# Vector engine's part of the expert tile loop: weight copies issued one unit at a time, the row combine split in two around them

A Trainium2 kernel in raw Bass, reviewed for correctness before it was run.

## The reference

~~~python
import numpy as np
import jax
import jax.numpy as jnp
def _softmax(x, axis=-1):
    return jax.nn.softmax(x, axis=axis)
def _gelu(x):
    return jax.nn.gelu(x, approximate=True)
def _silu(x):
    return jax.nn.silu(x)
def _sigmoid(x):
    return jax.nn.sigmoid(x)
def _layernorm(x, axis=-1, eps=1e-05):
    m = jnp.mean(x, axis=axis, keepdims=True)
    v = jnp.var(x, axis=axis, keepdims=True)
    return (x - m) / jnp.sqrt(v + eps)
def _scatter_add(tgt, idx, src, axis=0):
    return tgt.at[idx].add(src)
def _segment_sum(src, seg, n):
    return jax.ops.segment_sum(src, seg, n)
kernel_name = 'mk_adj_ffn_d1_adj_r2_343eee'
def setup_inputs(seed: int=0):
    np.random.seed(seed)
    _w = jnp.asarray
    def _rec_inputs():
        import jax
        import jax.numpy as jnp
        _gk = jax.random.key(seed)
        x = -8.015e-05 + 0.9999 * jax.random.normal(jax.random.fold_in(_gk, 1), (128, 128, 128), jnp.float32)
        _a = jax.random.bernoulli(jax.random.fold_in(_gk, 2), 0.03125, (128, 128, 128))
        _a = jnp.logical_or(_a, jnp.swapaxes(_a, -1, -2))
        _a = jnp.logical_or(_a, jnp.eye(128, dtype=bool))
        _af = _a.astype(jnp.float32)
        _af = _af * jax.random.uniform(jax.random.fold_in(_gk, 3), (128, 128, 128), jnp.float32, 0.05, 0.999837)
        adj = _af
        return (x, adj)
    x, adj = _rec_inputs()
    def _L0_gnn_setup():
        import jax, jax.numpy as jnp
        import numpy as np
        GROUPS = [list(range(25)), [0, 1, 2, 3, 4, 5, 6, 7, 8], [0, 9, 10, 11, 12, 13, 14], [6, 7, 8, 12, 13, 14], [3, 4, 5, 9, 10, 11]]
        B, N, D_IN, D_HID = (4096, 25, 128, 256)
        def _graph_conv(x, adj, W, b):
            n = adj.shape[-1]
            A = adj + jnp.eye(n, dtype=adj.dtype)
            deg = jnp.sum(A, axis=-1)
            deg_safe = jnp.where(deg == 0, 1.0, deg)
            dinv = jnp.where(deg == 0, 0.0, deg_safe ** (-0.5))
            norm_adj = dinv[:, :, None] * A * dinv[:, None, :]
            support = jnp.einsum('bnd,de->bne', x, W)
            out = jnp.einsum('bnm,bme->bne', norm_adj, support) + b
            return jax.nn.relu(out)
        key = jax.random.key(seed)
        ks = jax.random.split(key, 7)
        s1 = float(np.sqrt(6.0 / (D_IN + D_HID)))
        s2 = float(np.sqrt(6.0 / (D_HID + D_IN)))
        return {'x': jax.random.normal(ks[0], (B, N, D_IN), dtype=jnp.float32), 'adj': jax.random.uniform(ks[1], (B, N, N), dtype=jnp.float32), 'W1': jax.random.uniform(ks[2], (5, D_IN, D_HID), jnp.float32, -s1, s1), 'b1': jnp.zeros((5, D_HID), dtype=jnp.float32), 'W2': jax.random.uniform(ks[3], (5, D_HID, D_IN), jnp.float32, -s2, s2), 'b2': jnp.zeros((5, D_IN), dtype=jnp.float32), 'fusion_w': jnp.ones((5,), dtype=jnp.float32)}
    _L0_gnn_all = _L0_gnn_setup()
    _L0_gnn_in = {k: v for k, v in _L0_gnn_all.items() if k in ('W1', 'b1', 'W2', 'b2', 'fusion_w')}
    del _L0_gnn_all
    def _L0_ffn_setup():
        import jax, jax.numpy as jnp
        import numpy as np
        TOP_K = 2
        LN_EPS = 1e-05
        key = jax.random.key(seed)
        ks = jax.random.split(key, 8)
        B, S, D, E, H = (16, 512, 128, 8, 512)
        x = jax.random.normal(ks[0], (B, S, D), dtype=jnp.float32)
        Wr = jax.random.normal(ks[1], (D, E), dtype=jnp.float32) * 0.1
        br = jnp.zeros((E,), dtype=jnp.float32)
        ln_g = jnp.ones((E, D), dtype=jnp.float32)
        ln_b = jnp.zeros((E, D), dtype=jnp.float32)
        W1 = jax.random.normal(ks[2], (E, D, H), dtype=jnp.float32) * (1.0 / np.sqrt(D))
        b1 = jnp.zeros((E, H), dtype=jnp.float32)
        W2 = jax.random.normal(ks[3], (E, H, D), dtype=jnp.float32) * (1.0 / np.sqrt(H))
        b2 = jnp.zeros((E, D), dtype=jnp.float32)
        return {'x': x, 'Wr': Wr, 'br': br, 'ln_g': ln_g, 'ln_b': ln_b, 'W1': W1, 'b1': b1, 'W2': W2, 'b2': b2}
    _L0_ffn_all = _L0_ffn_setup()
    _L0_ffn_in = {k: v for k, v in _L0_ffn_all.items() if k in ('Wr', 'br', 'ln_g', 'ln_b', 'W1', 'b1', 'W2', 'b2')}
    del _L0_ffn_all
    return {'x': x, 'adj': adj, 'L0_gnn_W1': _L0_gnn_in['W1'], 'L0_gnn_b1': _L0_gnn_in['b1'], 'L0_gnn_W2': _L0_gnn_in['W2'], 'L0_gnn_b2': _L0_gnn_in['b2'], 'L0_gnn_fusion_w': _L0_gnn_in['fusion_w'], 'L0_ffn_Wr': _L0_ffn_in['Wr'], 'L0_ffn_br': _L0_ffn_in['br'], 'L0_ffn_ln_g': _L0_ffn_in['ln_g'], 'L0_ffn_ln_b': _L0_ffn_in['ln_b'], 'L0_ffn_W1': _L0_ffn_in['W1'], 'L0_ffn_b1': _L0_ffn_in['b1'], 'L0_ffn_W2': _L0_ffn_in['W2'], 'L0_ffn_b2': _L0_ffn_in['b2']}
def reference(x, adj, L0_gnn_W1, L0_gnn_b1, L0_gnn_W2, L0_gnn_b2, L0_gnn_fusion_w, L0_ffn_Wr, L0_ffn_br, L0_ffn_ln_g, L0_ffn_ln_b, L0_ffn_W1, L0_ffn_b1, L0_ffn_W2, L0_ffn_b2):
    import jax
    import jax.numpy as jnp
    def _L0_gnn_ref(x, adj, W1, b1, W2, b2, fusion_w):
        import jax, jax.numpy as jnp
        import numpy as np
        GROUPS = [list(range(25)), [0, 1, 2, 3, 4, 5, 6, 7, 8], [0, 9, 10, 11, 12, 13, 14], [6, 7, 8, 12, 13, 14], [3, 4, 5, 9, 10, 11]]
        B, N, D_IN, D_HID = (4096, 25, 128, 256)
        def _graph_conv(x, adj, W, b):
            n = adj.shape[-1]
            A = adj + jnp.eye(n, dtype=adj.dtype)
            deg = jnp.sum(A, axis=-1)
            deg_safe = jnp.where(deg == 0, 1.0, deg)
            dinv = jnp.where(deg == 0, 0.0, deg_safe ** (-0.5))
            norm_adj = dinv[:, :, None] * A * dinv[:, None, :]
            support = jnp.einsum('bnd,de->bne', x, W)
            out = jnp.einsum('bnm,bme->bne', norm_adj, support) + b
            return jax.nn.relu(out)
        norm_w = jax.nn.softmax(fusion_w)
        fused = jnp.zeros_like(x)
        for g, idx_list in enumerate(GROUPS):
            idx = jnp.asarray(idx_list)
            x_g = x[:, idx, :]
            adj_g = adj[:, idx][:, :, idx]
            h = _graph_conv(x_g, adj_g, W1[g], b1[g])
            out_g = _graph_conv(h, adj_g, W2[g], b2[g])
            fused = fused.at[:, idx, :].add(norm_w[g] * out_g)
        return fused
    def _L0_ffn_ref(x, Wr, br, ln_g, ln_b, W1, b1, W2, b2):
        import jax, jax.numpy as jnp
        import numpy as np
        TOP_K = 2
        LN_EPS = 1e-05
        B, S, D = x.shape
        N = B * S
        xt = x.reshape(N, D)
        logits = xt @ Wr + br
        probs = jax.nn.softmax(logits, axis=-1)
        top_p, top_idx = jax.lax.top_k(probs, TOP_K)
        weights = top_p / top_p.sum(axis=-1, keepdims=True)
        mu = xt.mean(axis=-1, keepdims=True)
        var = ((xt - mu) ** 2).mean(axis=-1, keepdims=True)
        xn = (xt - mu) * jax.lax.rsqrt(var + LN_EPS)
        xe = xn[None, :, :] * ln_g[:, None, :] + ln_b[:, None, :]
        h = jax.nn.gelu(jnp.einsum('end,edh->enh', xe, W1) + b1[:, None, :], approximate=False)
        y = jnp.einsum('enh,ehd->end', h, W2) + b2[:, None, :]
        y_tok = jnp.transpose(y, (1, 0, 2))
        sel = jnp.take_along_axis(y_tok, top_idx[:, :, None], axis=1)
        out = (weights[:, :, None] * sel).sum(axis=1)
        return out.reshape(B, S, D)
    x = x + _L0_gnn_ref(_layernorm(x, axis=-1), adj, L0_gnn_W1, L0_gnn_b1, L0_gnn_W2, L0_gnn_b2, L0_gnn_fusion_w)
    x = x + _L0_ffn_ref(_layernorm(x, axis=-1), L0_ffn_Wr, L0_ffn_br, L0_ffn_ln_g, L0_ffn_ln_b, L0_ffn_W1, L0_ffn_b1, L0_ffn_W2, L0_ffn_b2)
    return x
_drawn_inputs = setup_inputs
def setup_inputs(seed=0):
    import zlib
    import numpy as np
    out = dict(_drawn_inputs(seed))
    spreads = {'L0_gnn_b1': (0.0, 0.45),
     'L0_gnn_b2': (0.0, 0.34),
     'L0_gnn_fusion_w': (1.0, 0.6),
     'L0_ffn_br': (0.0, 0.1),
     'L0_ffn_ln_g': (1.0, 0.2),
     'L0_ffn_ln_b': (0.0, 0.1),
     'L0_ffn_b1': (0.0, 0.1),
     'L0_ffn_b2': (0.0, 0.1)}
    factors = {}
    for name, (base, spread) in spreads.items():
        noise = np.random.default_rng([zlib.crc32(name.encode()), seed]).standard_normal(out[name].shape)
        drawn = base * np.exp(spread * noise) if base else spread * noise
        out[name] = jnp.asarray(drawn.astype(out[name].dtype))
    for name, factor in factors.items():
        out[name] = (out[name] * factor).astype(out[name].dtype)
    return out
~~~

## The kernel before

This version passed the check below.

Parts that the change does not touch are left out, as marked.

~~~python
from contextlib import ExitStack
import concourse.bass as bass
import numpy as np
from concourse import mybir
ALU = mybir.AluOpType
ACT = mybir.ActivationFunctionType
AX_X = mybir.AxisListType.X
F32 = mybir.dt.float32
F16 = mybir.dt.float16
BF16 = mybir.dt.bfloat16
I32 = mybir.dt.int32
B = N = D = 128
GROUPS = [[(0, 25)], [(0, 9)], [(0, 1), (9, 6)], [(6, 3), (12, 3)], [(3, 3), (9, 3)]]
SIZE = [sum(c for _, c in r) for r in GROUPS]
BATCHES = [4, 8, 16, 16, 16]
OFF = [sum(SIZE[:g]) for g in range(6)]
OFF2 = [sum(s * s for s in SIZE[:g]) for g in range(6)]
NG = SIZE[0]
COLS = OFF[5]
HID = 256
ROWS = [BATCHES[g] * SIZE[g] for g in range(5)]
QUADS = [(g, q) for g in range(5) for q in range(B // BATCHES[g] // 4)]
NQ = len(QUADS)
E, H = 8, 512
HC = H // 128
PAIRS = E * (E - 1) // 2
CH = 32
CHUNKS = [(32, 32), (64, 32), (96, 32), (16, 16), (0, 16)]
NC = len(CHUNKS)
FOURS = [(c, j) for c in range(NC) for j in range(CHUNKS[c][1] // 4)]
FIRST4 = [FOURS.index((c, 0)) for c in range(NC)] + [len(FOURS)]
STATS_AT = {0: (1, 0), 1: (1, 1), 4: (2, 0), 5: (2, 1), 9: (3, 0)}
FACTORS_AT = {2: 1, 6: 2, 10: 3}
FOURS_AT = {0: (0, 2), 1: (4, 6), 3: (8,), 4: (10,), 5: (12,), 6: (14,),
            7: (16,), 8: (18,), 9: (20,), 10: (22,), 11: (24,), 12: (26,)}
TOP2_AT = {2: 0, 7: 1, 11: 2, 13: 3}
PAIR_AT = {3: 0, 8: 1, 12: 2, 14: 3}
PLACE_AT = {i + 1: c for i, c in PAIR_AT.items()}
SECOND_AT = 10
FIRST_AT = 15
EARLY = NQ - FIRST_AT
LOGW = 96
MEAN, NBIAS, RSTD, WA, WB, TOKEN = 0, 128, 129, 130, 131, 132
ROW = 133
REGION = B * N // 128 + 1
DUMMY = PAIRS * REGION
TILES = B * N // 128 + PAIRS
RING = 12
AHEAD = 2
BACK = 2
UNITS = 2 * RING
WRING = 8
BLOCK = 4 * H + D
TABLE = TILES + AHEAD
EPS = 1e-5
S64 = 64.0
S4096 = S64 * S64
NOWHERE = 1 << 20
NEG = -1e30
def build(nc, x, adj, gW1, gb1, gW2, gb2, fusion, Wr, br, ln_g, ln_b, W1, b1, W2, b2, out):
    with ExitStack() as ctx:
        def sb(name, shape, dt=F32):
            return ctx.enter_context(nc.sbuf_tensor(name, shape, dt))
        def sem(name):
            return ctx.enter_context(nc.semaphore(name))
        xg_dram = [nc.dram_tensor(f"xg{g}", [B, SIZE[g] * D], F32).ap() for g in range(5)]
        nt_dram = [nc.dram_tensor(f"nt{g}", [B, SIZE[g] ** 2], F32).ap() for g in range(5)]
        go_dram = [nc.dram_tensor(f"go{g}", [B, SIZE[g] * D], F32).ap() for g in range(5)]
        pay_dram = nc.dram_tensor("pay_rows", [(DUMMY + 1) * 128, ROW], F32).ap()
        out_rows = out.rearrange("b n d -> (b n) d")
        bank = [ctx.enter_context(nc.psum_tensor(f"bank{i}", [128, 512], F32)) for i in range(8)]
# ... lines 72 to 117 left out
        tint = sb("tint", [PAIRS, 2], I32)
        experts = sb("experts", [1, TABLE, 2], I32)
        place_of = sb("place_of", [1, TABLE], I32)
        padrow = sb("padrow", [1, 2, PAIRS])
# ... lines 122 to 126 left out
        split_w = sb("split_w", [128, E * BLOCK // 2])
        blocks_w = split_w[:, :].bitcast(F16).rearrange("p (e w) -> p e w", e=E)
        w1s = blocks_w[:, :, 0:2 * H].rearrange("p e (t h) -> p e t h", t=2)
        w2s = blocks_w[:, :, 2 * H:4 * H].rearrange("p e (c t d) -> p e c t d", c=HC, t=2)
        b2s = blocks_w[:, :, 4 * H:BLOCK]
        last_block = split_w[:, (E - 1) * BLOCK // 2:E * BLOCK // 2]
        b1f = last_block[0:E, 0:H]
# ... lines 134 to 152 left out
        def take(words, dt=F32):
            v = flat[:, at[0]:at[0] + words]
            at[0] += words
            return v if dt == F32 else v.bitcast(dt)
        prow = [take(ROW) for _ in range(RING)]
        orow = [take(D) for _ in range(RING)]
        at[0] += at[0] % 2
# ... lines 160 to 164 left out
        hl = [take(H // 2, F16) for _ in range(4)]
        wbuf = [take(BLOCK // 2, F16) for _ in range(WRING)]
        assert at[0] <= N * ROW
        in_graph = [sem(f"in_graph{k}") for k in range(3)]
# ... lines 169 to 239 left out
        xT_taken = sem("xT_taken")
        w_copied = sem("w_copied")
        hid_ready = sem("hid_ready")
        gelu_ready = sem("gelu_ready")
        high_ready = sem("high_ready")
        split_ready = sem("split_ready")
        e_ready = sem("e_ready")
        half_ready = sem("half_ready")
        row_ready = sem("row_ready")
        row_seen = sem("row_seen")
        ident_ready = sem("ident_ready")
        def load_values(ap, engine, max_val):
            return nc.values_load_multi_w_load_instructions(
                ap, engines=[engine], min_val=0, max_val=max_val,
                skip_runtime_bounds_check_because="the counts that the entries are computed from bound them")[1]
        def load_one(ap, engine, max_val):
            return load_values(ap, engine, max_val)[0]
        def write_padding(engine, kind, first):
            engine.wait_ge(table_ready, 1)
            for p in range(first, PAIRS, 2):
                r = load_one(padint[0:1, p:p + 1], kind, DUMMY * 128 - 128)
                engine.dma_start(pay_dram[bass.ds(r, 128), :], padding[:, :]).then_inc(pads_out, 16)
        block = ctx.enter_context(nc.Block())
        def w_bank(e):
            return bank[7] if e < EARLY else bank[e % 2]
        def by_pair(t, count):
            return t[:, 0:PAIRS * count].rearrange("p (a n) -> p a n", n=count)
        def square(g, t=acomp):
            return t[:, OFF2[g]:OFF2[g + 1]].rearrange("p (i j) -> p i j", j=SIZE[g])
        def x_bank(s):
            return bank[s % 2][:, 0:D].bitcast(F16)
        @block.sync
        def _(sp):
            for k, (a, b) in enumerate(((0, 9), (9, 17), (17, NG))):
                sp.dma_start(pay[:, a:b, 0:D], x[:, a:b, :]).then_inc(in_graph[k], 16)
                if a == 0:
# ... lines 276 to 322 left out
            done = 0
            for i, (g, q) in enumerate(QUADS):
                p = ROWS[g]
                if i + 2 < NQ:
# ... lines 327 to 333 left out
                if i == 3 + HC:
                    with nc.allow_non_contiguous_dma(reason="small columns of scales and biases"):
                        sp.dma_start(lng[:, :], ln_g.rearrange("e d -> d e")).then_inc(in_experts, 16)
                        sp.dma_start(lnb[:, :], ln_b.rearrange("e d -> d e")).then_inc(in_experts, 16)
# ... lines 338 to 346 left out
            sp.dma_start(pay_dram[DUMMY * 128:(DUMMY + 1) * 128, :], padding[:, :]).then_inc(pads_out, 16)
            write_padding(sp, mybir.EngineType.SP, 0)
            sp.wait_ge(pads_out, 16 * (PAIRS + 1))
            sp.wait_ge(rows_out, 16 * N)
            def load_tile(t, s, round_):
                r = load_one(place_of[0:1, bass.ds(t, 1)], mybir.EngineType.SP, DUMMY)
                r = sp.snap(r * 128)
                if round_ is not None:
                    sp.wait_ge(out_tile[s], round_ * 16)
                sp.dma_start(prow[s], pay_dram[bass.ds(r, 128), :]).then_inc(in_tile[s], 16)
            for t in range(RING):
                load_tile(t, t, None)
# ... lines 359 to 366 left out
        def _(pool):
# ... lines 368 to 414 left out
            pool.wait_ge(in_adj, 16)
            nc.gpsimd.tensor_scalar(adjs[:, 0:NG * NG:NG + 1], adjs[:, 0:NG * NG:NG + 1], 1.0, None, ALU.add)\
                .then_inc(adj_diag, 1)
            pool.wait_ge(adj_diag, 1)
# ... lines 419 to 429 left out
            def scatter_nodes(first, count):
                for n in range(first, first + count):
                    nc.gpsimd.indirect_dma_start(
                        out=pay_dram, out_offset=bass.IndirectOffsetOnAxis(ap=slot[:, n:n + 1], axis=0),
                        in_=pay[:, n, :], in_offset=None).then_inc(rows_out, 16)
            def sum_group(g):
# ... lines 436 to 441 left out
                for first, count in GROUPS[g]:
                    pool.dma_start(pay[:, first:first + count, 0:D],
                                   go_dram[g].rearrange("b (i d) -> b i d", d=D)[:, to:to + count, :],
                                   accum_op=ALU.add).then_inc(summed, 16)
                    to += count
            for c in range(NC):
# ... lines 448 to 455 left out
            def prepare(t, s, i, n):
                pool.wait_ge(in_tile[s % RING], 16 * (i + 1 + s // RING))
                pool.sem_inc(row_seen, 1)
                if n is not None:
                    pool.wait_ge(xt_ready, n)
                    pool.sem_inc(row_seen, 1)
                nc.gpsimd.tensor_scalar(xnt[s % 2][:, 1:D], prow[s % RING][:, 1:D], prow[s % RING][:, RSTD:RSTD + 1],
                                        prow[s % RING][:, NBIAS:NBIAS + 1], ALU.mult, ALU.add).then_inc(xin_own, 1)
                own = 2 * t + 1
                pool.wait_ge(xin_own, own)
                pool.sem_inc(row_seen, 1)
                nc.gpsimd.tensor_copy(xsplit[s % 2][:, 0:D], xnt[s % 2]).then_inc(xin_own, 1)
                pool.wait_ge(xin_own, own + 1)
                nc.gpsimd.tensor_tensor(xsplit[s % 2][:, D:2 * D], xnt[s % 2], xsplit[s % 2][:, 0:D], ALU.subtract)\
                    .then_inc(xin_ready, 1)
            def scatter(s, n):
                pool.wait_ge(row_ready, n)
                pool.sem_inc(row_seen, 1)
                nc.gpsimd.indirect_dma_start(
                    out=out_rows, out_offset=bass.IndirectOffsetOnAxis(ap=prow[s][:, TOKEN:TOKEN + 1].bitcast(I32), axis=0),
                    in_=orow[s], in_offset=None, bounds_check=last_token, oob_is_err=False).then_inc(out_tile[s], 16)
            pool.sem_inc(row_ready, 2 * 4)
            pool.wait_ge(rows_out, 16 * N)
            for k in range(2):
# ... lines 480 to 495 left out
        def _(act):
# ... lines 497 to 570 left out
            for i in range(NQ):
# ... lines 572 to 576 left out
                post(i)
                if i in STATS_AT and STATS_AT[i] in ((1, 1), (2, 1), (3, 0)):
                    root1(STATS_AT[i][0])
                if i in FACTORS_AT:
# ... lines 581 to 583 left out
                for k in FOURS_AT.get(i + 1, ())[0:1]:
                    normalise(k)
                    normalise(k + 1)
                if i >= SECOND_AT and i < SECOND_AT + E - 1:
                    if i == SECOND_AT:
                        act.wait_ge(in_experts, 16 * (1 + HC + 3))
# ... lines 590 to 604 left out
            high2(E - 1)
            write_padding(act, mybir.EngineType.Activation, 1)
            def take_x(s, n):
                act.wait_ge(xt_ready, n)
# ... lines 609 to 613 left out
            def high(v, n):
                act.wait_ge(gelu_ready, n)
                act.wait_ge(e_ready, n)
                nc.scalar.activation(hh[v % 4], hid[v % 4], ACT.Copy, scale=S64).then_inc(high_ready, 1)
            act.sem_inc(gelu_ready, 1)
            act.sem_inc(high_ready, 2)
            act.wait_ge(rows_out, 16 * N)
            take_x(0, 1)
# ... lines 622 to 636 left out
        def _(pe):
# ... lines 638 to 647 left out
            def logits(k):
                c, j = FOURS[k]
                pe.wait_ge(yT_ready, k + 1)
                if j == 0 and c >= 1:
                    pe.wait_ge(logits_taken, c)
                for n in range(4):
# ... lines 654 to 773 left out
            def first_layer(v, n):
                if v % 2 == 0:
                    pe.wait_ge(xT_taken, n)
                pe.wait_ge(w_copied, n)
                w, x2 = wbuf[v % WRING], xT[v // 2 % 2]
                for c in range(HC):
                    o = bank[2 + v % 4][:, c * 128:(c + 1) * 128]
# ... lines 781 to 785 left out
            def second_layer(v, n):
                if v % 2 == 0:
                    pe.wait_ge(row_ready, n)
                w = wbuf[v % WRING][:, 2 * H:BLOCK]
                o = bank[6 + v // 2 % 2][:, v % 2 * D:(v % 2 + 1) * D]
                nc.tensor.matmul(o, ones64[:, :], w[:, 2 * H:2 * H + D], start=True, stop=False)
# ... lines 792 to 797 left out
                last.then_inc(e_ready, 1)
            pe.sem_inc(e_ready, 5)
            pe.wait_ge(rows_out, 16 * N)
            pe.wait_ge(ident_ready, 1)
# ... lines 802 to 822 left out
        def _(dve):
            own = [0]
            V = nc.vector
# ... lines 826 to 829 left out
            def moments(count, r):
                me, mo, qe, qo = (stat[:, 0:count, k] for k in (1, 4, 2, 5))
                V.tensor_tensor(mom[:, 0, 0:count], me, mo, ALU.subtract)
                V.tensor_tensor(mom[:, 1, 0:count], me, mo, ALU.add)
                link(V.tensor_tensor(mom[:, 2, 0:count], qe, qo, ALU.add))
                link(V.scalar_tensor_tensor(out=mom[:, 3, 0:count], in0=mom[:, 0, 0:count], scalar=D / 4.0,
                                            in1=mom[:, 0, 0:count], op0=ALU.mult, op1=ALU.mult))
                link(V.tensor_tensor(mom[:, 4, 0:count], mom[:, 2, 0:count], mom[:, 3, 0:count], ALU.add))
                V.tensor_scalar(ln[:, r, 0, 0:count], mom[:, 4, 0:count], 1.0 / D, None, ALU.mult).then_inc(var_ready, 1)
            for j in range(NG):
# ... lines 840 to 849 left out
            for j in range(NG // 2):
                last = V.tensor_scalar(xn[:, j, :], pay[:, j, 0:D], ln[:, 0, 2, j:j + 1], ln[:, 0, 5, j:j + 1],
                                       ALU.mult, ALU.add)
            last.then_inc(xn_done, 1)
            dve.wait_ge(consts, 1)
            V.tensor_copy(ident16[:, :], ident[:, :]).then_inc(ident_ready, 1)
            dve.wait_ge(adj_copied, 1)
            for g in range(5):
                last = V.tensor_reduce(deg[:, 0, OFF[g]:OFF[g + 1]], square(g), AX_X, ALU.add)
            link(last)
            link(V.tensor_scalar(deg[:, 1, :], deg[:, 0, :], 0.0, None, ALU.is_equal))
            V.tensor_tensor(deg[:, 2, :], deg[:, 0, :], deg[:, 1, :], ALU.add).then_inc(deg_ready, 1)
            link(V.tensor_scalar(deg[:, 4, :], deg[:, 1, :], -1.0, 1.0, ALU.mult, ALU.add))
            dve.wait_ge(root_ready, 2)
            link(V.reciprocal(deg[:, 5, :], deg[:, 3, :]))
# ... lines 865 to 875 left out
            def stats(c, part):
                first, count = CHUNKS[c]
                if part == 0 and c < NC - 1:
                    dve.wait_ge(in_chunk[c], 16)
                if c >= 3:
# ... lines 881 to 905 left out
                                            op0=ALU.mult, op1=ALU.mult))
                link(V.tensor_tensor(row[:, :, NBIAS], mom[:, 3, m], row[:, :, RSTD], ALU.mult))
            def over(v):
                return v.rearrange("p (n o) -> p n o", o=1).to_broadcast([128, v.shape[1], E])
            def top2(c):
                dve.wait_ge(logits_ready, FIRST4[c + 1])
                first, count = CHUNKS[c]
                m = slice(0, count)
                revb = rev[:, :].rearrange("p (o e) -> p o e", o=1).to_broadcast([128, count, E])
                brbb = brb[:, :].rearrange("p (o e) -> p o e", o=1).to_broadcast([128, count, E])
                V.tensor_tensor(logit[:, m, :], bank[7][:, 0:count * E].rearrange("p (n e) -> p n e", e=E), brbb, ALU.add)\
                    .then_inc(logits_taken, 1)
                dve.wait_ge(logits_taken, c + 1)
                for k in range(2):
                    link(V.tensor_reduce(small[:, k, m], logit[:, m, :], AX_X, ALU.max))
                    link(V.tensor_tensor(pick[:, m, :], logit[:, m, :], over(small[:, k, m]), ALU.is_ge))
                    link(V.tensor_tensor(score[:, m, :], pick[:, m, :], revb, ALU.mult))
                    link(V.tensor_reduce(small[:, 2 + k, m], score[:, m, :], AX_X, ALU.max))
                    if k == 0:
                        link(V.tensor_tensor(pick[:, m, :], revb, over(small[:, 2, m]), ALU.is_equal))
                        link(V.scalar_tensor_tensor(out=logit[:, m, :], in0=pick[:, m, :], scalar=NEG,
                                                    in1=logit[:, m, :], op0=ALU.mult, op1=ALU.add))
                V.tensor_tensor(small[:, 5, m], small[:, 1, m], small[:, 0, m], ALU.subtract).then_inc(gap_ready, 1)
            def pair(c):
                first, count = CHUNKS[c]
                m = slice(0, count)
                V.tensor_tensor(small[:, 7, m], small[:, 2, m], small[:, 3, m], ALU.max)
                V.tensor_tensor(small[:, 8, m], small[:, 2, m], small[:, 3, m], ALU.min)
                link(V.tensor_tensor(small[:, 9, m], small[:, 2, m], small[:, 3, m], ALU.is_gt))
                V.tensor_scalar(small[:, 10, m], small[:, 7, m], -0.5, E / 2.0, ALU.mult, ALU.add)
                link(V.tensor_tensor(small[:, 11, m], small[:, 7, m], small[:, 8, m], ALU.subtract))
                link(V.scalar_tensor_tensor(out=small[:, 12, m], in0=small[:, 7, m], scalar=E - 1.0,
                                            in1=small[:, 10, m], op0=ALU.add, op1=ALU.mult))
                link(V.scalar_tensor_tensor(out=small[:, 13, m], in0=small[:, 12, m], scalar=-1.0,
                                            in1=small[:, 11, m], op0=ALU.add, op1=ALU.add))
                link(V.tensor_tensor(
                    by_pair(onehot, count), small[:, 13, m].rearrange("p (o n) -> p o n", o=1).to_broadcast([128, PAIRS, count]),
                    pairs[:, :].rearrange("p (a o) -> p a o", o=1).to_broadcast([128, PAIRS, count]), ALU.is_equal))
                flat_size = PAIRS * count
                link(V.tensor_tensor_scan(running[:, 0:flat_size], restart[count][:, :], onehot[:, 0:flat_size], 0.0,
                                          ALU.mult, ALU.add))
                V.tensor_tensor(seen[:, c + 1, :], seen[:, c, :], by_pair(running, count)[:, :, count - 1], ALU.add).then_inc(seen_ready, 1)
                V.tensor_scalar(small[:, 14, m], small[:, 13, m], float(REGION * 128), None, ALU.mult).then_inc(hot_ready, 1)
                dve.wait_ge(exp_ready, c + 1)
                link(V.tensor_scalar(small[:, 10, m], small[:, 6, m], 1.0, S4096, ALU.add, ALU.mult))
                link(V.reciprocal(small[:, 11, m], small[:, 10, m]))
                link(V.tensor_tensor(small[:, 12, m], small[:, 6, m], small[:, 11, m], ALU.mult))
                link(V.tensor_tensor(small[:, 10, m], small[:, 11, m], small[:, 12, m], ALU.subtract))
                link(V.tensor_tensor(small[:, 15, m], small[:, 10, m], small[:, 9, m], ALU.mult))
                row = pay[:, first:first + count, :]
                V.tensor_tensor(row[:, :, WA], small[:, 12, m], small[:, 15, m], ALU.add)
                V.tensor_tensor(row[:, :, WB], small[:, 11, m], small[:, 15, m], ALU.subtract)
            def place(c):
                dve.wait_ge(rank_ready, c + 1)
                half = PAIRS // 2
                first, count = CHUNKS[c]
                m = slice(0, count)
                for b in range(2):
                    s = slice(b * half, (b + 1) * half)
                    last = V.tensor_tensor(by_pair(rank, count)[:, s, :], bank[5 + b][:, 0:half * count].rearrange("p (a n) -> p a n", n=count),
                                           by_pair(onehot, count)[:, s, :], ALU.mult)
                last.then_inc(rank_taken, 1)
                dve.wait_ge(rank_taken, c + 1)
                link(V.tensor_reduce(small[:, 12, m], by_pair(rank, count).rearrange("p a n -> p n a"), AX_X, ALU.add))
                V.tensor_tensor(slot[:, first:first + count], small[:, 12, m], small[:, 14, m], ALU.add)\
                    .then_inc(slots_ready, 1)
            dve.wait_ge(in_gw, 16 * 5)
            V.tensor_reduce(fstat[:, 0:1], fus[:, :], AX_X, ALU.max, negate=True).then_inc(fmax_ready, 1)
            stats(0, 0)
            stats(0, 1)
            dve.wait_ge(fexp_ready, 1)
            link(V.reciprocal(fstat[:, 2:3], fstat[:, 1:2]))
            link(V.tensor_scalar(fus[:, :], fus[:, :], fstat[:, 2:3], None, ALU.mult))
            link(V.tensor_tensor(wb2[:, :, :], wb2[:, :, :],
                                 fus[:, :].rearrange("p (g o) -> p g o", o=1).to_broadcast([128, 5, D]), ALU.mult))
            def blocks(i):
                g, q = QUADS[i]
                p, s, n = ROWS[g], SIZE[g], BATCHES[g]
                dve.wait_ge(in_pack[i % 2], 32 * (i // 2 + 1))
                if i >= 3:
                    dve.wait_ge(o_ready, i - 2)
                for k in range(4):
                    last = V.tensor_tensor(
                        bd[0:p, i % 3, k, 0:p].rearrange("p (b n) -> p b n", n=s),
                        npack[0:p, i % 2, k, 0:s].rearrange("p (o n) -> p o n", o=1).to_broadcast([p, n, s]),
                        mask[min(g, 3)][0:p, :].rearrange("p (b o) -> p b o", o=1).to_broadcast([p, n, s]), ALU.mult)
                last.then_inc(bd_ready, 1)
            def take_z(i):
                p4 = 4 * ROWS[QUADS[i][0]]
                dve.wait_ge(z_ready, i + 1)
                if i >= 2:
                    dve.wait_ge(h_ready, i - 1)
                V.tensor_copy(zs[:, i % 2, 0:p4], bank[0][:, 0:p4]).then_inc(zs_ready, 1)
            def take_s(i):
                p = ROWS[QUADS[i][0]]
                dve.wait_ge(s_ready, i + 1)
                if i >= 2:
                    dve.wait_ge(o_ready, i - 1)
                V.tensor_copy(ss[0:p, i % 2, :, :], bank[3][0:p, :].rearrange("p (k d) -> p k d", d=D)).then_inc(ss_ready, 1)
            def take_o(i):
                g = QUADS[i][0]
                p = ROWS[g]
                dve.wait_ge(o_ready, i + 1)
                if i >= 2:
                    dve.wait_ge(go_out[i % 2], 16 * (i // 2))
                V.scalar_tensor_tensor(
                    out=gpost[0:p, i % 2, :, :], in0=bank[4][0:p, :].rearrange("p (k d) -> p k d", d=D),
                    scalar=fus[0:p, g:g + 1],
                    in1=wb2[0:p, g, :].rearrange("p (o d) -> p o d", o=1).to_broadcast([p, 4, D]),
                    op0=ALU.mult, op1=ALU.add).then_inc(gpre_ready, 1)
            def mix_for(e):
                if e == 0:
                    dve.wait_ge(in_experts, 16 * (1 + HC + 3))
                    link(V.tensor_scalar(g64[:, :], lng[:, :], S64, None, ALU.mult))
                elif e >= 2:
                    dve.wait_ge(w1_ready, e - 1)
                V.tensor_scalar(pick64[:, e % 2, 0:1], ident[0:E, e:e + 1], S64, None, ALU.mult)
                link(V.tensor_scalar(mix[:, e % 2, :], ident[:, :], g64[:, e:e + 1], None, ALU.mult))
                link(V.tensor_scalar(mix[0:1, e % 2, :], ones64[0:1, :], lng[0:1, e:e + 1], -1.0, ALU.mult, ALU.mult))
                V.tensor_scalar(mix[:, e % 2, 0:1], lnb[:, e:e + 1], S64, None, ALU.mult).then_inc(mix_ready, 1)
            def low1(e):
                dve.wait_ge(w1_high, e + 1)
                V.tensor_tensor(w1s[:, e, 1, :], w_bank(e)[:, :], w1s[:, e, 0, :], ALU.subtract).then_inc(w1_low, 1)
            def low2(e):
                dve.wait_ge(w2_high, e + 1)
                V.scalar_tensor_tensor(out=w2s[:, e, :, 1, :], in0=w2f[:, e, :, :], scalar=S64,
                                       in1=w2s[:, e, :, 0, :], op0=ALU.mult, op1=ALU.subtract).then_inc(w2_low, 1)
            factors(0)
            blocks(0)
            blocks(1)
            take_z(0)
            take_z(1)
            row_factors(0)
            for i in range(NQ):
                take_s(i)
                if i + 2 < NQ:
                    blocks(i + 2)
                if i in STATS_AT:
                    stats(*STATS_AT[i])
                if i - 1 in FACTORS_AT:
                    row_factors(FACTORS_AT[i - 1])
                if i in TOP2_AT:
                    top2(TOP2_AT[i])
                if i in PAIR_AT:
                    pair(PAIR_AT[i])
                if i in PLACE_AT:
                    place(PLACE_AT[i])
                take_o(i)
                if i + 2 < NQ:
                    take_z(i + 2)
                if i in FACTORS_AT:
                    factors(FACTORS_AT[i])
                if SECOND_AT <= i < SECOND_AT + E - 1:
                    low2(i - SECOND_AT)
                if i >= FIRST_AT:
                    low1(i - FIRST_AT)
                if i >= FIRST_AT - 1:
                    mix_for(i - FIRST_AT + 1)
            for e in range(EARLY, EARLY + 3):
                if e + 1 < EARLY + 3:
                    mix_for(e + 1)
                low1(e)
            stats(NC - 1, 0)
            factors(NC - 1)
            row_factors(NC - 1)
            top2(NC - 1)
            pair(NC - 1)
            place(NC - 1)
            dve.wait_ge(cnt_ready, 1)
            V.tensor_tensor(padint[:, :], bank[2][0:1, 0:PAIRS], padrow[:, 0, :], ALU.add)
            link(V.tensor_scalar(tint[:, 0:1], bank[7][0:PAIRS, 0:1], 127.0, None, ALU.add))
            link(V.tensor_scalar(tint[:, 1:2], tint[:, 0:1], 7, None, ALU.arith_shift_right))
            V.tensor_copy(tcnt[:, 1:2], tint[:, 1:2]).then_inc(ntile_ready, 1)
            dve.wait_ge(tincl_ready, 1)
            link(V.tensor_copy(tcnt[:, 2:3], bank[3][0:PAIRS, 0:1]))
            link(V.tensor_tensor(tcnt[:, 3:4], tcnt[:, 2:3], tcnt[:, 1:2], ALU.subtract))
            V.tensor_copy(tcnt[:, 4:6], bank[3][0:PAIRS, 1:3])
            V.tensor_tensor(tcnt[:, 6:7], bank[3][0:PAIRS, 3:4], tcnt[:, 3:4], ALU.subtract)
            V.tensor_scalar(ahead[:, :], tline[:, :], tcnt[:, 3:4], None, ALU.is_ge)
            link(V.tensor_scalar(inpair[:, :], tline[:, :], tcnt[:, 2:3], None, ALU.is_ge))
            V.tensor_tensor(inpair[:, :], ahead[:, :], inpair[:, :], ALU.subtract).then_inc(member_ready, 1)
            dve.wait_ge(trow_ready, 1)
            V.tensor_copy(experts[:, :, :].rearrange("p t k -> p k t"),
                          bank[4][0:1, 0:2 * TABLE].rearrange("p (k t) -> p k t", k=2))
            link(V.scalar_tensor_tensor(out=ahead[0:1, :], in0=bank[4][0:1, 2 * TABLE:3 * TABLE], scalar=2.0 * DUMMY,
                                        in1=tline[0:1, :], op0=ALU.add, op1=ALU.add))
            V.tensor_scalar(place_of[:, :], ahead[0:1, :], float(DUMMY), None, ALU.min).then_inc(table_ready, 1)
            V.memset(b2s[:, :, :], 0.0).then_inc(b2_cleared, 1)
            for e in range(EARLY + 3, E):
                mix_for(e)
            for e in range(EARLY + 3, E):
                low1(e)
            low2(E - 1)
            dve.wait_ge(in_b2, 32)
            dve.wait_ge(b2_cleared, 1)
            by_e = (lambda v: v.rearrange("p (e d) -> p e d", e=E))
            V.tensor_scalar(b2s[0:1, :, :], by_e(b2f[0:1, :]), S64, None, ALU.mult)
            link(V.tensor_scalar(b2hi[32:33, 0:E * D], b2f[32:33, :], S64, None, ALU.mult))
            V.scalar_tensor_tensor(out=b2s[32:33, :, :], in0=by_e(b2f[32:33, :]), scalar=S64, in1=by_e(b2hi[32:33, 0:E * D]),
                                   op0=ALU.mult, op1=ALU.subtract).then_inc(b2_done, 1)
            def copy_weights(t, s):
                pair = load_values(experts[0:1, bass.ds(t, 1), :].rearrange("p t k -> p (t k)"), mybir.EngineType.DVE, E - 1)
                for k in range(2):
                    V.tensor_copy(wbuf[(2 * s + k) % WRING], blocks_w[:, bass.ds(pair[k], 1), :].rearrange("p e w -> p (e w)"))\
                        .then_inc(w_copied, 1)
            def low(v, n):
                dve.wait_ge(high_ready, n)
                V.scalar_tensor_tensor(out=hl[v % 4], in0=hid[v % 4], scalar=S64, in1=hh[v % 4], op0=ALU.mult,
                                       op1=ALU.subtract).then_inc(split_ready, 1)
            def combine(t, s):
                r, b = prow[s % RING], bank[6 + s % 2]
                V.scalar_tensor_tensor(out=orow[s % RING], in0=b[:, 0:D], scalar=r[:, WA:WA + 1], in1=r[:, 0:D],
                                       op0=ALU.mult, op1=ALU.add).then_inc(half_ready, 1)
                dve.wait_ge(half_ready, t + 1)
                V.scalar_tensor_tensor(out=orow[s % RING], in0=b[:, D:2 * D], scalar=r[:, WB:WB + 1], in1=orow[s % RING],
                                       op0=ALU.mult, op1=ALU.add).then_inc(row_ready, 2)
            dve.sem_inc(split_ready, 4)
            dve.wait_ge(rows_out, 16 * N)
            dve.wait_ge(table_ready, 1)
            dve.wait_ge(b2_done, 1)
            dve.wait_ge(w1_low, E)
            dve.wait_ge(w2_low, E)
            copy_weights(0, 0)
            for u in range(UNITS):
                t = u // 2
                dve.wait_ge(e_ready, u + 1)
                if u % 2 == 0:
                    copy_weights(t + 1, t + 1)
                    if t >= 3:
                        combine(t - 3, t - 3)
                if u >= 2:
                    low(u - 2, u + 1)
            with dve.Fori(1, TILES // RING) as i:
                for v in range(UNITS):
                    t = i * RING + v // 2
                    n = dve.snap(i * UNITS + (v + 1))
                    dve.wait_ge(e_ready, n)
                    if v % 2 == 0:
                        copy_weights(t + 1, v // 2 + 1)
                        combine(t - 3, v // 2 - 3)
                    low(v - 2, n)
            for u in range(2 * TILES, 2 * TILES + 5):
                t = u // 2
                dve.wait_ge(e_ready, u + 1)
                if u % 2 == 0:
                    combine(t - 3, t - 3)
                if u < 2 * TILES + 2:
                    low(u - 2, u + 1)
_INS = ['x', 'adj', 'L0_gnn_W1', 'L0_gnn_b1', 'L0_gnn_W2', 'L0_gnn_b2', 'L0_gnn_fusion_w', 'L0_ffn_Wr', 'L0_ffn_br',
        'L0_ffn_ln_g', 'L0_ffn_ln_b', 'L0_ffn_W1', 'L0_ffn_b1', 'L0_ffn_W2', 'L0_ffn_b2']
def kernel(**inputs):
    import numpy as _np
    import concourse.bacc as _bacc
    from concourse import mybir as _mybir
    from concourse.bass_utils import run_bass_kernel_spmd as _run
    nc = _bacc.Bacc("TRN2", target_bir_lowering=False, num_devices=1)
    arrays, args = {}, []
    for name in _INS:
        a = _np.ascontiguousarray(inputs[name])
        arrays[f"in_{name}"] = a
        args.append(nc.dram_tensor(f"in_{name}", a.shape, _mybir.dt.from_np(a.dtype), kind="ExternalInput").ap())
    args.append(nc.dram_tensor("out_0", (B, N, D), _mybir.dt.float32, kind="ExternalOutput").ap())
    build(nc, *args)
    r = _run(nc, [arrays], core_ids=[0])
    return r.results[0]["out_0"]
~~~

## The change

The Vector engine's steady loop used to copy both experts' weight blocks at every even unit, followed by a combine whose second half had to wait for its first. The rewrite loads a tile's two expert numbers before the `e_ready` wait and copies one block per unit, so the work is spread evenly. It also places that copy between the two halves of the combine, so that the `half_ready` wait is covered by useful work. `half_ready` now starts at 5 and rises by 2 per tile, so the loop's existing counter `n` can serve as its wait value.

~~~diff
--- before.py
+++ after.py
@@ -1102,54 +1102,65 @@
             V.tensor_scalar(b2s[0:1, :, :], by_e(b2f[0:1, :]), S64, None, ALU.mult)
             link(V.tensor_scalar(b2hi[32:33, 0:E * D], b2f[32:33, :], S64, None, ALU.mult))
             V.scalar_tensor_tensor(out=b2s[32:33, :, :], in0=by_e(b2f[32:33, :]), scalar=S64, in1=by_e(b2hi[32:33, 0:E * D]),
                                    op0=ALU.mult, op1=ALU.subtract).then_inc(b2_done, 1)
-            def copy_weights(t, s):
-                pair = load_values(experts[0:1, bass.ds(t, 1), :].rearrange("p t k -> p (t k)"), mybir.EngineType.DVE, E - 1)
-                for k in range(2):
-                    V.tensor_copy(wbuf[(2 * s + k) % WRING], blocks_w[:, bass.ds(pair[k], 1), :].rearrange("p e w -> p (e w)"))\
-                        .then_inc(w_copied, 1)
+            def load_pair(t):
+                return load_values(experts[0:1, bass.ds(t, 1), :].rearrange("p t k -> p (t k)"), mybir.EngineType.DVE, E - 1)
+            def copy_weights(v, e):
+                V.tensor_copy(wbuf[v % WRING], blocks_w[:, bass.ds(e, 1), :].rearrange("p e w -> p (e w)"))\
+                    .then_inc(w_copied, 1)
             def low(v, n):
                 dve.wait_ge(high_ready, n)
                 V.scalar_tensor_tensor(out=hl[v % 4], in0=hid[v % 4], scalar=S64, in1=hh[v % 4], op0=ALU.mult,
                                        op1=ALU.subtract).then_inc(split_ready, 1)
-            def combine(t, s):
+            def combine_a(s):
                 r, b = prow[s % RING], bank[6 + s % 2]
                 V.scalar_tensor_tensor(out=orow[s % RING], in0=b[:, 0:D], scalar=r[:, WA:WA + 1], in1=r[:, 0:D],
-                                       op0=ALU.mult, op1=ALU.add).then_inc(half_ready, 1)
-                dve.wait_ge(half_ready, t + 1)
+                                       op0=ALU.mult, op1=ALU.add).then_inc(half_ready, 2)
+            def combine_b(s, n):
+                r, b = prow[s % RING], bank[6 + s % 2]
+                dve.wait_ge(half_ready, n)
                 V.scalar_tensor_tensor(out=orow[s % RING], in0=b[:, D:2 * D], scalar=r[:, WB:WB + 1], in1=orow[s % RING],
                                        op0=ALU.mult, op1=ALU.add).then_inc(row_ready, 2)
             dve.sem_inc(split_ready, 4)
+            dve.sem_inc(half_ready, 5)
             dve.wait_ge(rows_out, 16 * N)
             dve.wait_ge(table_ready, 1)
             dve.wait_ge(b2_done, 1)
             dve.wait_ge(w1_low, E)
             dve.wait_ge(w2_low, E)
-            copy_weights(0, 0)
+            for v, e in enumerate(load_pair(0)):
+                copy_weights(v, e)
             for u in range(UNITS):
                 t = u // 2
+                if u % 2 == 0:
+                    pair_ab = load_pair(t + 1)
                 dve.wait_ge(e_ready, u + 1)
-                if u % 2 == 0:
-                    copy_weights(t + 1, t + 1)
-                    if t >= 3:
-                        combine(t - 3, t - 3)
+                if u % 2 == 0 and t >= 3:
+                    combine_a(t - 3)
+                copy_weights(u + 2, pair_ab[u % 2])
+                if u % 2 == 0 and t >= 3:
+                    combine_b(t - 3, u + 1)
                 if u >= 2:
                     low(u - 2, u + 1)
             with dve.Fori(1, TILES // RING) as i:
                 for v in range(UNITS):
-                    t = i * RING + v // 2
                     n = dve.snap(i * UNITS + (v + 1))
+                    if v % 2 == 0:
+                        pair_ab = load_pair(i * RING + (v // 2 + 1))
                     dve.wait_ge(e_ready, n)
                     if v % 2 == 0:
-                        copy_weights(t + 1, v // 2 + 1)
-                        combine(t - 3, v // 2 - 3)
+                        combine_a(v // 2 - 3)
+                    copy_weights(v + 2, pair_ab[v % 2])
+                    if v % 2 == 0:
+                        combine_b(v // 2 - 3, n)
                     low(v - 2, n)
             for u in range(2 * TILES, 2 * TILES + 5):
                 t = u // 2
                 dve.wait_ge(e_ready, u + 1)
                 if u % 2 == 0:
-                    combine(t - 3, t - 3)
+                    combine_a(t - 3)
+                    combine_b(t - 3, u + 1)
                 if u < 2 * TILES + 2:
                     low(u - 2, u + 1)
 _INS = ['x', 'adj', 'L0_gnn_W1', 'L0_gnn_b1', 'L0_gnn_W2', 'L0_gnn_b2', 'L0_gnn_fusion_w', 'L0_ffn_Wr', 'L0_ffn_br',
         'L0_ffn_ln_g', 'L0_ffn_ln_b', 'L0_ffn_W1', 'L0_ffn_b1', 'L0_ffn_W2', 'L0_ffn_b2']
~~~

## The check

The check is the build for the chip, then a run in the instruction-level simulator with its race detector on. The run must end, and the outputs must be finite and agree with the reference within bounds. The ways it can end:

A. it passes
B. a data race: two accesses to the same memory (SBUF, PSUM or DRAM) that nothing orders, a PSUM bank conflict among them
C. a semaphore race: a wait that different increments can meet, or an increment or clear that is not ordered with a wait and can change what the wait sees
D. deadlock or hang: instructions wait on each other for ever, whether the build finds the cycle, the simulator stops, or the run times out
E. NaN or inf turns up in an output or on the way
F. wrong values: finite, but they differ from the reference by more than the check allows
G. a read of memory that was never written or still holds another tile's data, or an access out of bounds
H. the build refuses the kernel: no space, an operand or instruction that the hardware rules do not allow, or a check of the builder such as low-precision accumulation
I. the chip stops the program with an error

## The review, before the run

**Weight ring, WAR.** At unit u the Vector engine writes `wbuf[(u + 2) % 8]`, which last held unit u-6.
- The guard is `dve.wait_ge(e_ready, u + 1)`. `pe.sem_inc(e_ready, 5)` offsets the count, so u-4 second layers (units 0..u-5) have finished.
- The old code also overwrote the slot of unit u-5 at this point, so the new order has one unit more slack.
- In the loop, `UNITS` = 24 is a multiple of `WRING` = 8, so `(v + 2) % WRING` is the right slot on every trip.

**Weight ring, RAW.** Two copies run before the loop and one per unit after it, so `w_copied` is u+3 after unit u and covers units 0..u+2.
- `first_layer` waits unconditionally with `pe.wait_ge(w_copied, n)`, for odd units as well. The wait does not depend on blocks arriving in pairs.
- The total is 2 + 312 = 314, as before.

**Deadlock.** At the end of an even unit `w_copied` is now one lower, so this needs tracing.
- The offsets (`split_ready` 4, `e_ready` 5, `row_ready` 8) imply that PE step u runs `first_layer(u, u+1)` and `second_layer(u-4, u+1)`.
- `first_layer(u)` then needs the copy made at Vector unit u-2. That unit needs only PE step u-3.
- Even a wait two counts higher would be met at Vector unit u, which depends on PE step u-1.
- At the start, units 0 to 4 pass on the initial 5 of `e_ready`. Unit 5 needs `second_layer(0)`, whose split was made by `low(0, 3)` at unit 2. No cycle appears.

**half_ready.** Only the Vector engine is seen to increment it or wait on it.
- At even u = 2t, `combine_a(t - 3)` is the (t-2)th, giving 5 + 2(t-2) = u+1, exactly the value `combine_b` waits for.
- First use: u=6, value 7. First loop unit: u=24, ten combines, 25. Epilogue: u=312, 154 combines, 313; u=316 gives 317.
- The wait cannot be met without the newest `combine_a`. The fixed start is the same pattern as `dve.sem_inc(split_ready, 4)`.

**orow and PSUM banks 6 and 7.**
- `combine_b` reads what `combine_a` wrote, ordered by `dve.wait_ge(half_ready, n)`. The copy between them touches only `wbuf` and `split_w`.
- `row_ready` still rises by 2, in `combine_b`, after both bank reads. PE reuses tile t-3's bank for tile t-1 at step 2t+2, which needs `row_ready` at least 2t+3, so `combine_b(t-3)` must be done.
- The negative index `v // 2 - 3` wraps correctly: -3 % 12 = 9 and -3 % 2 = 1, matching tile 9 of the previous round.
- Reuse of `orow` and `prow` twelve tiles later still depends on the unchanged chain through `out_tile`, `in_tile` and `e_ready`.

**Register values.** This place deserves the least trust: `pair_ab[1]` is now used one unit after its load, across another `dve.snap`.
- The next `load_pair` comes only at the next even unit, after both values are used. At `v == 0` the loop reloads, so nothing is carried over the back edge.
- Loading before the `e_ready` wait is safe, because `experts` is final once `dve.wait_ge(table_ready, 1)` passes.
- The expert order is right: even u takes `pair_ab[0]` for unit 2(t+1), and odd u takes `pair_ab[1]` for unit 2(t+1)+1.
- The largest index is 12·12 + 11 + 1 = 156, inside `TABLE` = 158.

**First copies.** `enumerate(load_pair(0))` gives units 0 and 1, after the waits on `rows_out`, `b2_done`, `w1_low` and `w2_low`.

**Numerics.** The operations and operands are the same; only the issue order differs. The epilogue keeps its three combines (153, 154, 155) and two `low` calls (310, 311).

What stays open is the omitted PE loop body, which the semaphore offsets pin down quite closely.

Chances: A 0.91, B 0.02, C 0.015, D 0.02, E 0.003, F 0.012, G 0.005, H 0.013, I 0.002.

Forecast: A

## The result

The version passed the check.

## Which parts matter

Each of these was run through the same check:

- the change without its part at lines 1123 to 1123 (from `dve.wait_ge(rows_out, 16 * N)`) of the kernel before: deadlocked ("DeadlockException: Deadlock detected! / simulate(): machine quiescent with 5 timeline(s) still parked — deadlock: /   core 0 I-1247: parked on SemWait { wait: SyncWait { sync_type: semaphore, id: 209, ant_name: Some("row_ready"), wait_mode: sem_ge_imm, wait_value: Some(9), wait_reg: None }, receive_overhead_ns: 8 }")

## Why

**The split combine.** `combine_b` reads the `orow` tile that `combine_a` has just written on the same engine. The order comes from `.then_inc(half_ready, 2)` in `combine_a` and `dve.wait_ge(half_ready, n)` in `combine_b`.

- The wait value is the unit counter u+1, and a combine happens at every even u from 6. With the start of 5 from `dve.sem_inc(half_ready, 5)`, the semaphore holds 5 + 2 = 7 after the first `combine_a`, where 7 is asked.
- Before any `combine_a` it holds u-1 and after it u+1, so the wait needs the newest first half.
- By the same count a start of 6 would also meet both conditions. A start of 7 would let the wait pass before `combine_a` finished and leave `orow` unordered; a start of 4 would hang (none of the three was run).

**The run that decides.** The part left out at line 1123 is, by the count of lines in the diff, `dve.sem_inc(half_ready, 5)`. Without it the first `combine_a` brings `half_ready` to 2, while `combine_b(0, 7)` waits for 7.

- On the Vector engine that wait stands in code order before the instruction that carries `.then_inc(row_ready, 2)`. In the code shown only a later `combine_a`, behind the same wait, would raise `half_ready` again.
- So the Vector engine parks at unit 6, and `row_ready` stays at the 8 given by `pool.sem_inc(row_ready, 2 * 4)`. The reported instruction was parked on `row_ready` with wait value 9, which agrees.
- The message does not name that instruction's engine. `second_layer` on PE and `scatter` on Pool both wait on `row_ready`, with loop bodies left out.

**Weight blocks, one per unit.** The copy at unit u writes `wbuf[(u + 2) % 8]`, last used by unit u-6. `dve.wait_ge(e_ready, u + 1)` with the initial 5 shows units 0 to u-5 done.

- The reader is ordered by `pe.wait_ge(w_copied, n)`, which stands outside the `if v % 2 == 0` of `first_layer`. Had it been inside, an odd unit could have read a block not yet copied (not run).
- Two copies before the loop and one per unit keep `w_copied` at u+3 after unit u.

**Progress.** An odd unit's copy is now made one Vector unit later. If PE step u asks for `w_copied` u+1, it needs the copy of Vector unit u-2, whose `e_ready` wait is met by PE step u-3. That copy also stands behind the previous unit's `low`, which needs `high_ready` u-2, so only units up to u-5. Both lie behind PE's position, so no cycle closes. The step numbers are inferred from the semaphore offsets.

**Banks 6 and 7.** After Pool's starting 8, in the code shown, `row_ready` still rises only in `combine_b`, after both halves of the bank have been read. Moving that increment to `combine_a` could have let Pool's `scatter` read `orow` before `combine_b` has written it (not run).

**Expert registers.** `pair_ab[1]` is used one unit after its load, across a `dve.snap`. Each pair is reloaded only at the next even unit, and `v == 0` reloads it on every loop trip. The passing run supports this for the simulator.

The evidence does not settle which of the other lines are necessary, since only one part was left out in a run. It says nothing on speed.

## On a chip

The Trainium skill's SBUF page says a Vector copy in a 2-port mode and a GpSimd instruction lock each other out of a shared port pair. What spreading the weight copies over the units does to Pool's work and scatters on a chip is therefore open. No chip run or timing is shown.

## The review in hindsight

The forecast was right. The deciding step was the count under `half_ready`: "At even u = 2t, `combine_a(t - 3)` is the (t-2)th, giving 5 + 2(t-2) = u+1, exactly the value `combine_b` waits for." The run without the start of 5 deadlocked, which shows that a starting value was needed and not decoration.

There is one small gap, in the deadlock step. "That unit needs only PE step u-3" considers the `e_ready` wait alone. The copy at Vector unit u-2 also stands behind the `low` of unit u-3, and for odd units this is new: the old code made that copy at unit u-3, ahead of that `low`. Its wait needs `high_ready` u-2, and with the initial 2 that means units up to u-5, so the conclusion stands. The step should still have named that wait.

## What to carry to other kernels

When a semaphore's wait value is replaced by a shared loop counter, recount three things together: the starting value, the increment per trip, and the first trip that waits. Check the value both before and after the increment whose work the wait guards: after it the wait must pass, and before it the wait must not. In the run here, leaving out the line with the starting value ended in a deadlock, and the wait the tool printed was on a different semaphore further down the chain.
